# A change to a kernel

A Trainium2 kernel in Tile. Each change is traced through the code before it is run; then its result is given, and at the end why.

## The inputs

From the reference program:

~~~python
kernel_name = 'mk_conv_preact_d2_conv_nchw256_7c378b'
~~~

The reference program's inputs, by name, type and shape:

~~~text
x: float32 [2, 256, 64, 64]
L0_conv_gamma: float32 [256]
L0_conv_beta: float32 [256]
L0_conv_W_in: float32 [1024, 256]
L0_conv_conv_w: float32 [512, 1, 4]
L0_conv_conv_b: float32 [512]
L0_conv_W_xp: float32 [48, 512]
L0_conv_W_dt: float32 [512, 16]
L0_conv_b_dt: float32 [512]
L0_conv_A_log: float32 [512, 16]
L0_conv_D: float32 [512]
L0_conv_W_out: float32 [256, 512]
L0_conv_W1: float32 [1024, 256]
L0_conv_b1: float32 [1024]
L0_conv_W2: float32 [256, 1024]
L0_conv_b2: float32 [256]
L1_conv_qkv_w: float32 [768, 256]
L1_conv_qkv_b: float32 [768]
~~~

## The kernel

This version passes the check below. Parts that the changes do not touch are left out, as marked.

~~~python
import heapq
import itertools
import math
from contextlib import ExitStack
import concourse.bass as bass
import concourse.tile as tile
from concourse import mybir
from concourse._compat import with_exitstack
from concourse.masks import make_identity
F32 = mybir.dt.float32
F32R = mybir.dt.float32r
AF = mybir.ActivationFunctionType
ALU = mybir.AluOpType
AX = mybir.AxisListType
PSUM = bass.MemoryType.PSUM
DRAM = bass.MemoryType.DRAM
P = 128
T = 512
GROUP = 8
HEADS = 8
D = 32
# ... lines 22 to 28 stand in the diff
    out += [small.tile([P, 2], F32, name=f"gn_sc{k}") for k in range(KC)]
# ... lines 30 to 51 stand in the diff
        self.now = 0
        self.waiting = []
    def start(self, slot, gen):
        self.waiting.append([slot, gen])
    def run(self):
        for entry in list(self.waiting):
            if entry[0] <= self.now:
                try:
                    entry[0] = self.now + (next(entry[1]) or 1)
# ... lines 61 to 66 stand in the diff
        self.bufs, self.free = bufs, free
        self.asked = 0
        self.given = []
class Buf:
    def __init__(self, ring=None, parts=1, tile=None):
        self.ring, self.parts, self.tile = ring, parts, tile
        self.left, self.free, self.given = 0, 0.0, False
    def __getitem__(self, part):
        return (self, part)
class Plan:
    HANDOVER = {"PE": 0.22, "ACT": 0.12, "DVE": 0.12, "POOL": 0.12, "SP": 0.2}
    AGAIN = {"PE": 0.0, "ACT": 0.13, "DVE": 0.2, "POOL": 0.13, "SP": 0.0}
    TABLE = 1.4
    TABLES = {"exp": "natural_log_exp_and_others", "gelu": "gelu_and_others", "silu": "silu_and_others"}
    class Task:
        pass
    def __init__(self, nc):
        self.nc = nc
        self.tasks = []
        self.writer, self.readers = {}, {}
    @staticmethod
    def keys(items):
        for item in items:
            if isinstance(item, Buf):
                for part in range(item.parts):
                    yield item, part
            else:
                yield item
    def add(self, engine, due, cost, emit, reads=(), writes=(), tables=(), lands=0.0):
        if engine == "SP" and due < 32:
            cost = min(cost, 0.8)
        task = Plan.Task()
        task.engine, task.due, task.cost, task.emit = engine, due, cost, emit
        task.tables, task.lands, task.at = tables, lands, len(self.tasks)
        deps = set()
        reads, writes = list(self.keys(reads)), list(self.keys(writes))
        for key in reads:
            deps.add(self.writer.get(key))
        for key in writes:
            deps.add(self.writer.get(key))
            deps.update(self.readers.get(key, ()))
        for key in reads:
            self.readers.setdefault(key, []).append(task)
        for key in writes:
# ... lines 111 to 114 left out
        for dep in deps:
            dep.behind.append(task)
        task.bufs = list({id(b): b for b, _ in reads + writes}.values())
# ... lines 118 to 122 left out
        self.tasks.append(task)
    def room(self, task, now):
        taken = {}
        for buf in task.bufs:
# ... lines 127 to 129 left out
            n = taken[ring] = taken.get(ring, -1) + 1
# ... lines 131 to 137 left out
    def order(self):
        waiting = {}
        for task in self.tasks:
            waiting.setdefault(task.engine, [])
            if not task.deps:
                waiting[task.engine].append(task)
# ... lines 144 to 149 left out
        while len(out) < len(self.tasks):
# ... lines 151 to 153 left out
            for engine, tasks in waiting.items():
                if free[engine] > now:
# ... lines 156 to 159 left out
                for task in tasks:
                    if task.ready <= now and task.due <= dues[oldest].due + HORIZON:
                        rank = (task.due + (SWITCH if task.tables and table not in task.tables else 0), task.at)
# ... lines 163 to 168 left out
                out.append(task)
# ... lines 170 to 175 left out
                free[engine] = end
                done = end + task.lands
# ... lines 178 to 180 left out
                for buf in task.new:
                    buf.ring.given.append(buf)
                    buf.given = True
                for buf in task.bufs:
                    buf.left -= 1
                    buf.free = max(buf.free, done + self.HANDOVER[engine])
                    if not buf.left:
                        heapq.heappush(times, buf.free)
                for other in task.behind:
                    other.deps -= 1
                    handover = self.AGAIN if other.engine == engine else self.HANDOVER
                    other.ready = max(other.ready, done + handover[engine])
                    if not other.deps:
                        waiting[other.engine].append(other)
                        heapq.heappush(times, other.ready)
# ... lines 196 to 207 left out
def mamba_stage(ctx, tc, xs, stats_out, consts, w, outs, scratch):
    nc = tc.nc
    ident, gmat, lnmat, eps_t = consts
    IMAGES = len(xs)
    C, L = xs[0].shape
    KC = C // P
# ... lines 214 to 219 left out
    HID = w["W1T"].shape[1]
# ... lines 221 to 228 left out
    wp = ctx.enter_context(tc.tile_pool(name="l0w", bufs=1))
    sb = ctx.enter_context(tc.tile_pool(name="l0s", bufs=2))
    dr = ctx.enter_context(tc.tile_pool(name="l0d", bufs=2, space=DRAM))
    ps = ctx.enter_context(tc.tile_pool(name="l0ps", bufs=2, space=PSUM))
    def ring(name, bufs, n=1, pool=None, rows=P, dtype=F32, free=False):
        return Ring(pool or sb, [rows, T] if n == 1 else [rows, n, T], name, bufs, dtype, free)
    mm = ring("mm", 3, pool=ps, free=True)
# ... lines 236 to 242 left out
    r_da0, r_da1 = ring("da0", 3, pool=sc), ring("da1", 2, pool=ps)
    r_bn, r_dbu1 = ring("bn", 2, pool=ps), ring("dbu1", 2, 2, pool=sc)
    r_h, r_y = ring("h", 5, 2, pool=sc), ring("y", 1, pool=ps)
    r_proj, r_bc = ring("proj", 2), ring("bc", 1, rows=NP, pool=sc)
    r_hid, r_xb = ring("hid", 1, KH), ring("x_back", 1, KC)
    r_gn = Ring(sb, [P, 8], "gn", 2)
    plan = Plan(nc)
    add = plan.add
    def image_tile(x, t):
        return x.rearrange("(k p) l -> p k l", p=P)[:, :, bass.ts(t, T)]
    stats_in = [wp.tile([P, KC, NT, nc.vector.BN_STATS_DIM], F32, name=f"stats_in{b}") for b in range(IMAGES)]
    stats_bufs = [Buf(parts=KC * NT, tile=s) for s in stats_in + stats_out]
    def first(b, t, due):
        xt = Buf(r_h)
        load = lambda: nc.sync.dma_start(xt.tile, image_tile(xs[b], t))
        stats = lambda k: nc.vector.bn_stats(stats_in[b][:, k, t, :], xt.tile[:, k, :])
        if b == 0:
            xt.tile = r_h.make()
            load()
            for k in range(KC):
                stats(k)
            return
        add("SP", due + 8, 0.8, load, [], [xt], lands=3.0)
        for k in range(KC):
            add("DVE", due + 1.5, 0.7, lambda k=k: stats(k), [xt], [stats_bufs[b][k * NT + t]])
    with tc.manual_schedule():
# ... lines 269 to 272 left out
        r_yn.given.append(first_yn)
        nc.sync.dma_start(first_yn.tile, image_tile(xs[0], 0))
    def load_rows(name, src, k):
        t = wp.tile([P, k, src.shape[1]], F32, name=name)
        nc.sync.dma_start(t, src.rearrange("(k p) f -> p k f", p=P))
        return t
    def load_vec(name, src, k):
        t = wp.tile([P, k], F32, name=name)
# ... lines 281 to 284 left out
    conv_w = wp.tile([P, KD, TAPS], F32, name="conv_w")
# ... lines 286 to 290 left out
    neg_a = wp.tile([P, KD, QUAD, NQ], F32, name="neg_a")
# ... lines 292 to 296 left out
    d_vec = load_vec("d_vec", w["D"], KD)
    perm = r_yn.make()[:, 0, 0:P]
    nc.sync.dma_start(perm, w["perm"])
    sum4 = wp.tile([P, PQ], F32, name="sum4")
# ... lines 301 to 303 left out
    nc.scalar.activation(neg_a, neg_a, AF.Exp)
    nc.vector.tensor_scalar_mul(neg_a, neg_a, -1.0)
    diag_d = wp.tile([P, KD, P], F32, name="diag_d")
    for k in range(KD):
        nc.vector.tensor_scalar_mul(diag_d[:, k, :], perm, d_vec[:, k : k + 1])
    taps = wp.tile([P, KD, TAPS, P], F32, name="taps")
# ... lines 310 to 312 left out
    w_dt = wp.tile([NS, 2, DI], F32R, name="w_dt")
    nc.gpsimd.memset(w_dt.bitcast(F32), 0.0)
    pick = wp.tile([NS, NQ, P], F32R, name="pick")
# ... lines 316 to 320 left out
    projs = [wp.tile([NS, T], F32R, name=f"proj{i}") for i in range(2)]
# ... lines 322 to 324 left out
    w_out, w_1, w_2 = (
        wp.tile([P, k, C if name != "w_1" else HID], F32, name=name)
# ... lines 327 to 329 left out
    def load_late():
        nc.sync.dma_start(b_qkv, w["qkv_b"].rearrange("(k p) -> p k", p=P))
        for tile_, name in ((w_out, "W_outT"), (w_1, "W1T"), (w_2, "W2T")):
            nc.sync.dma_start(tile_, w[name].rearrange("(k p) f -> p k f", p=P))
    state = wp.tile([P, IMAGES, KD, QUAD, NQ], F32, name="state")
    nc.vector.memset(state, 0.0)
    halo = wp.tile([P, IMAGES, KD, HALO], F32, name="halo")
# ... lines 337 to 339 left out
    scales = wp.tile([P, IMAGES + 1, KC, 2], F32, name="scales")
    scales_buf = Buf(parts=(IMAGES + 1) * KC, tile=scales)
    stored = [Buf() for _ in range(IMAGES * NT)]
    b_qkv = wp.tile([P, 3 * KC], F32, name="b_qkv")
    def matmul(out, pairs):
        for i, (lhsT, rhs) in enumerate(pairs):
            nc.tensor.matmul(out, lhsT=lhsT, rhs=rhs, start=(i == 0), stop=(i == len(pairs) - 1))
    def group_norm(b, k, due):
        s = Buf(r_gn)
        p1, p2 = Buf(mm), Buf(mm)
# ... lines 350 to 358 left out
        def root():
            nc.scalar.activation(s.tile[:, 5:6], p2.tile[:, 0:1], AF.Ln, bias=eps_t)
            nc.scalar.activation(scales[:, b, k, 1:2], s.tile[:, 5:6], AF.Exp, scale=-0.5)
# ... lines 362 to 366 left out
        add("PE", due, 0.4, lambda: matmul(p1.tile[:, 0:1], [(gmat, s.tile[:, 0:1])]), [s], [p1])
        add("DVE", due + 1, 0.6, spread, [p1], [s])
        add("PE", due - 1.5, 0.4, lambda: matmul(p2.tile[:, 0:1], [(gmat, s.tile[:, 4:5])]), [s], [p2])
        add("ACT", due, 0.6, root, [p2], [s, out], ("exp",))
        add("DVE", due - 7.5, 0.2, shift, [s], [out])
    class Tile:
# ... lines 373 to 375 left out
    def front(i):
# ... lines 377 to 380 left out
        def norm(k):
            y = yn.tile[:, k, :]
            nc.scalar.activation(y, y, AF.Identity, bias=scales[:, b, k, 0:1], scale=scales[:, b, k, 1:2])
# ... lines 384 to 387 left out
        mean = Buf(mm)
        add("PE", due - 40, 1.72, lambda: matmul(mean.tile, [(lnmat, yn.tile[:, k, :]) for k in range(KC)]), [yn], [mean])
        sq = [Buf(r_tmp) for _ in range(KC)]
        var = Buf(mm)
# ... lines 392 to 397 left out
        def rstd():
            nc.scalar.activation(var.tile, var.tile, AF.Ln, bias=eps_t)
            nc.scalar.activation(var.tile, var.tile, AF.Exp, scale=-0.5)
        add("PE", due - 41.5, 1.72, lambda: matmul(var.tile, [(lnmat, s.tile) for s in sq]), sq, [var])
        add("ACT", due - 36.5, 1.19, rstd, [], [var], ("exp",))
        for k in range(KC):
            def scale(k=k):
                y = yn.tile[:, k, :]
                nc.vector.scalar_tensor_tensor(y, y, gamma[:, k : k + 1], var.tile, ALU.mult, ALU.mult)
            def shift(k=k):
                y = yn.tile[:, k, :]
                nc.scalar.activation(y, y, AF.Identity, bias=beta[:, k : k + 1])
            add("DVE", due - 45, 0.66, scale, [var], [yn[k]])
# ... lines 411 to 414 left out
        pp, bc = Buf(mm), Buf(r_bc)
# ... lines 416 to 419 left out
        def halves():
# ... lines 421 to 425 left out
        add("ACT", due - 3, 0.48, lambda: nc.scalar.copy(proj.tile[:NP, :], pp.tile[:NP, :]), [pp], [proj])
        add("ACT", due - 13.5, 0.48, lambda: nc.scalar.copy(bc.tile, pp.tile[:NP, :]), [pp], [bc])
        add("SP", due - 14, 0.4, store_bc, [bc], [d.bc], lands=1.6)
        add("DVE", due - 16, 0.72, halves, [pp, proj], [proj])
# ... lines 430 to 432 left out
    def conv(d, b, k, due):
        px, pc, xm = Buf(mm), Buf(mm), Buf(r_xm, 2)
        h = halo_buf[b * KD + k]
        def project():
            matmul(px.tile, [(w_in[:, c, bass.ts(k, P)], d.yn.tile[:, c, :]) for c in range(KC)])
        def convolve():
            matmul(pc.tile, [(taps[:, k, j, :], xm.tile[:, j : j + T]) for j in range(TAPS)])
        def silu():
            nc.scalar.activation(d.u[k].tile, pc.tile, AF.Silu, bias=conv_b[:, k : k + 1])
        add("PE", due - 10, 1.72, project, [d.yn], [px, xm])
        add("ACT", due - 5, 0.15, lambda: nc.scalar.copy(xm.tile[:, 0:HALO], halo[:, b, k, :]), [h], [xm[0]])
        add("ACT", due + 2, 0.49, lambda: nc.scalar.copy(xm.tile[:, HALO:], px.tile), [px], [xm[1]])
        add("ACT", due + 4, 0.25, lambda: nc.scalar.copy(halo[:, b, k, :], xm.tile[:, T:]), [xm], [h])
        add("PE", due + 4.5, 3.44, convolve, [xm], [pc, d.u[k]])
        add("ACT", due + 0.5, 0.59, silu, [pc], [d.u[k]], ("silu",))
    def softplus(d, k, due):
        pd, dt, lw, w1 = Buf(mm), Buf(r_dt), Buf(r_lw), Buf(r_tmp)
        bias = b_dt[:, k : k + 1]
        d.dt[k], d.dtu[k] = Buf(), Buf()
        def exps():
            nc.scalar.activation(dt.tile, pd.tile, AF.Relu, bias=bias)
            nc.scalar.activation(pd.tile, pd.tile, AF.Abs, bias=bias)
            nc.scalar.activation(pd.tile, pd.tile, AF.Exp, scale=-1.0)
        def logs():
            nc.scalar.activation(lw.tile, pd.tile, AF.Ln, bias=1.0)
            nc.scalar.activation(w1.tile, pd.tile, AF.Identity, bias=1.0)
# ... lines 459 to 463 left out
        add("PE", due - 3.5, 0.5, lambda: matmul(pd.tile, [(w_dt[:, i, bass.ts(k, P)], d.proj.tile) for i in range(2)]), [d.proj], [pd, dt, lw])
# ... lines 465 to 472 left out
    def gate(d, k, due):
        pz, z = Buf(mm), Buf(r_z)
        d.z.append(z)
        def project():
            matmul(pz.tile, [(w_in[:, c, bass.ds(DI + k * P, P)], d.yn.tile[:, c, :]) for c in range(KC)])
        add("PE", due + 7.5, 1.72, project, [d.yn], [pz, z])
        add("ACT", due + 9, 0.5, lambda: nc.scalar.activation(z.tile, pz.tile, AF.Silu), [pz], [z], ("silu",))
    def back(i):
# ... lines 481 to 484 left out
        for m in range(KC):
            po = Buf(mm)
            def project(k, po=po, m=m):
                if k == 0 and b == 0:
                    nc.tensor.matmul(po.tile, lhsT=ident, rhs=yn.tile[:, m, :], start=True, stop=False)
                nc.tensor.matmul(
                    po.tile,
                    lhsT=w_out[:, k, bass.ts(m, P)],
# ... lines 493 to 500 left out
            if b == 0:
                keep = lambda m=m, po=po: nc.scalar.copy(yn.tile[:, m, :], po.tile)
                add("ACT", due + 2 * m + 8.5, 0.49, keep, [po], [yn[m]])
# ... lines 504 to 509 left out
        for f in range(KH):
            ph = Buf(mm)
            def up(f=f, ph=ph):
                matmul(ph.tile, [(w_1[:, c, bass.ts(f, P)], yn.tile[:, c, :]) for c in range(KC)])
            def gelu(f=f, ph=ph):
                nc.scalar.activation(hid.tile[:, f, :], ph.tile, AF.Gelu, bias=b_1[:, f : f + 1])
            add("PE", due + 5 + 1.5 * f + 0.5, 1.72, up, [yn], [ph, hid if f == 0 else hid[f]])
            add("ACT", due + 6 + 1.5 * f - 6.5, 0.59, gelu, [ph], [hid[f]], ("gelu",))
        for m in range(KC):
            acc = Buf(mm)
            def down(f, acc=acc, m=m):
# ... lines 521 to 524 left out
                for f in (f, f + 1):
                    nc.tensor.matmul(
                        acc.tile, lhsT=w_2[:, f, bass.ts(m, P)], rhs=hid.tile[:, f, :], start=False, stop=(f == KH - 1)
# ... lines 528 to 532 left out
            def end(m=m, acc=acc):
                x = xt.tile[:, m, :]
                if b == 0:
                    nc.scalar.activation(x, acc.tile, AF.Identity, bias=b_2[:, m : m + 1])
                else:
                    nc.vector.scalar_tensor_tensor(x, acc.tile, b_2[:, m : m + 1], x, ALU.add, ALU.add)
            def stats(m=m):
# ... lines 540 to 544 left out
            add("DVE", due + 25 + 4 * m - 0.5, 0.61, stats, [xt[m]], [stats_bufs[IMAGES + b][m * NT + t]])
        store = lambda: nc.sync.dma_start(image_tile(outs[b], t), xt.tile)
        add("SP", due + 29.5, 1.7, store, [xt], [stored[b * NT + t]], lands=3.3)
    def qkv(b, t, due):
        hid = Buf(r_hid, KH)
        halves = [hid[5], hid[6]]
        def flat(a, n):
            return hid.tile[:, a : a + n, :].rearrange("p a t -> p (a t)")
        def weights(c, at, n):
            return flat(0, 3)[:, c * 3 * C + at : c * 3 * C + at + n]
        def load_weights(c):
            nc.sync.dma_start(weights(c, 0, 3 * C), w["qkv_wT"][c * P : (c + 1) * P, :])
        def load():
            nc.sync.dma_start(hid.tile[:, 3:5, :], image_tile(outs[b], t))
        def norm(k):
            x = hid.tile[:, 3 + k, :]
            sc = scales[:, IMAGES + b, k, :]
            nc.scalar.activation(x, x, AF.Identity, bias=sc[:, 0:1], scale=sc[:, 1:2])
# ... lines 563 to 568 left out
        for n, (i, m) in enumerate(((1, 0), (1, 1), (0, 0), (0, 1))):
            pm = Buf(mm)
            def project(i=i, m=m, pm=pm):
                matmul(pm.tile, [(weights(c, i * C + m * P, P), hid.tile[:, 3 + c, :]) for c in range(KC)])
            def high(i=i, m=m, pm=pm):
                bias = b_qkv[:, i * KC + m : i * KC + m + 1]
                nc.scalar.activation(hid.tile[:, 5, :].bitcast(F32R), pm.tile, AF.Identity, bias=bias)
            def low(i=i, m=m, pm=pm):
                bias = b_qkv[:, i * KC + m : i * KC + m + 1]
                nc.vector.scalar_tensor_tensor(
                    hid.tile[:, 6, :].bitcast(F32R), pm.tile, bias, hid.tile[:, 5, :], ALU.add, ALU.subtract
# ... lines 580 to 584 left out
            at = due + 3 + 2.2 * n
            add("PE", at - 3, 1.72, project, [hid[k] for k in range(5)], [pm, *halves])
            add("ACT", at - 6, 0.59, high, [pm], [hid[5]])
            add("DVE", at - 4.5, 0.66, low, [pm, hid[5]], [hid[6]])
            add("SP", at - 6, 1.7, store, halves, [], lands=3.3)
        for j in range(0, T // P, 2):
            pv = Buf(mm)
            def project(j=j, pv=pv):
                for n in range(2):
                    rows = bass.ts(j + n, P)
                    matmul(pv.tile[:, bass.ts(n, C)], [(hid.tile[:, 3 + c, rows], weights(c, 2 * C, C)) for c in range(KC)])
# ... lines 596 to 602 left out
            at = due + 4 + 2.2 * j
            add("PE", at + 0.5, 1.72, project, [hid[k] for k in range(5)], [pv, hid[7]])
            add("ACT", at - 5.5, 0.49, lambda pv=pv: nc.scalar.copy(hid.tile[:, 7, :], pv.tile), [pv], [hid[7]])
            add("SP", at - 9, 1.0, store, [hid[7]], [], lands=2.5)
    class Step:
# ... lines 608 to 613 left out
    def pooled(pair):
        return pair * 11 % 16 < 11
    def load_rep(g, src, rep, at, quarter):
        def load():
            rows = src.tile.rearrange("(c j) t -> c (j t)", j=QUAD)[:, quarter * T : (quarter + 2) * T]
            nc.sync.dma_start(rep.tile[:, at : at + 2, :], rows.unsqueeze(1).to_broadcast([PQ, QUAD, 2 * T]))
        add("SP", g - 5.5, 1.7, load, [src], [rep[at], rep[at + 1]], lands=3.3)
    def load_row(g, ring_, at):
        i, _, qd, _ = where(g)
        row = Buf(ring_)
        def load():
            src = tiles[i].bc.tile[at + qd * QUAD : at + (qd + 1) * QUAD, :]
# ... lines 626 to 628 left out
    def step(g):
# ... lines 630 to 641 left out
        if k == 0 and quarter == 0:
            d.b.append(load_row(g, r_b, 0))
            d.c.append(load_row(g, r_c, N))
# ... lines 645 to 652 left out
        def decay(j):
            scale = neg_a[:, k, quarter + j, qd : qd + 1]
            nc.scalar.activation(da[j].tile, dt.tile[:, j, :], AF.Exp, scale=scale)
# ... lines 656 to 667 left out
        def keep():
            nc.scalar.copy(state[:, b, k, quarter : quarter + 2, qd : qd + 1], h.tile[:, :, T - 1 : T])
# ... lines 670 to 681 left out
        add("ACT", g - 13, 0.1, keep, [h], [state_buf[at] for at in states])
# ... lines 683 to 688 left out
        pair = [steps.pop(g - 1), steps.pop(g)]
        def add_up():
            if qd == 0:
                nc.tensor.matmul(y.tile, lhsT=diag_d[:, k, :], rhs=d.u[k].tile, start=True, stop=False)
            for j in range(QUAD):
                nc.tensor.matmul(
                    y.tile[j * PQ : (j + 1) * PQ, :],
                    lhsT=sum4,
                    rhs=pair[j // 2].h.tile[:, j % 2, :],
# ... lines 698 to 700 left out
        add("PE", g - 2, 1.92 if qd == 0 else 1.06, add_up, [s.h for s in pair] + ([d.u[k]] if qd == 0 else []), [y])
        if qd == NQ - 1:
            add("DVE", g + 8, 0.58, lambda: nc.vector.tensor_mul(d.z[k].tile, y.tile, d.z[k].tile), [y], [d.z[k]])
# ... lines 704 to 711 left out
    for i, d in enumerate(tiles):
# ... lines 713 to 728 left out
class Scratch:
    def __init__(self, pool, groups, L):
        self.qk = pool.tile([groups, 2, L // T, 2, D, 4, T], F32, name="qk_dram")
        self.v = pool.tile([groups, P, L // P, P], F32, name="v_dram")
        self.x = pool.tile([groups, P, L], F32, name="x_dram")
    def image(self, b):
        return self.x[b * KG : (b + 1) * KG].rearrange("g c t -> (g c) t")
def load_stack(queue, dst, src, which):
    src = src.rearrange("s c h t -> s c (h t)")
    dst = dst.rearrange("p h t -> p (h t)").bitcast(F32)
    for i in range(2):
        if which:
            queue.dma_start(dst[2 * i * D : 2 * (i + 1) * D, :], src.rearrange("s c x -> (s c) x"))
        else:
            for j in range(2):
                queue.dma_start(dst[(2 * i + j) * D : (2 * i + j + 1) * D, :], src[i])
@with_exitstack
def attention(ctx, tc, stats, consts, w, outs, scratch, range_t):
    nc = tc.nc
    ident, gmat, _, eps_t = consts
    C, L = outs[0].shape
    KC = C // P
    NT = L // T
    NC = L // P
    SCALE = 1.0 / math.sqrt(D)
    p2 = ctx.enter_context(tc.tile_pool(name="l1p2", bufs=2))
    wp = ctx.enter_context(tc.tile_pool(name="l1w", bufs=1))
    ps_s = ctx.enter_context(tc.tile_pool(name="l1pss", bufs=1, space=PSUM))
    ps_o = ctx.enter_context(tc.tile_pool(name="l1pso", bufs=1, space=PSUM))
    b_qkv = wp.tile([P, 3 * KC], F32, name="b_qkv")
    nc.sync.dma_start(b_qkv, w["qkv_b"].rearrange("(k p) -> p k", p=P))
    ones = wp.tile([P, D], F32, name="ones")
    nc.gpsimd.memset(ones, 1.0)
    v = wp.tile([P, NC, C], F32, name="v")
    kp = ctx.enter_context(tc.tile_pool(name="l1k", bufs=NT))
    ep = ctx.enter_context(tc.tile_pool(name="l1e", bufs=3))
    ec = ctx.enter_context(tc.tile_pool(name="l1c", bufs=2))
    p1 = ctx.enter_context(tc.tile_pool(name="l1p1", bufs=1))
    p3 = ctx.enter_context(tc.tile_pool(name="l1p3", bufs=2))
    kq = ctx.enter_context(tc.tile_pool(name="l1kq", bufs=1))
    w_qkv = wp.tile([P, KC, 3 * C], F32, name="w_qkv")
# ... lines 770 to 785 stand in the diff
    xn = {}
    def load_x(t):
        if t >= NT:
            return
        if t < 2:
            if t == 0:
                xn["q"] = p2.tile([P, 4, T], F32R, name="q").bitcast(F32)
            xn[t] = xn["q"][:, KC * t : KC * t + KC, :]
        else:
            if t % 2 == 0:
                xn["e"] = ep.tile([P, 4, T], F32, name="e")
            at = KC * (t % 2)
            xn[t] = xn["e"][:, at : at + KC, :]
        nc.sync.dma_start(xn[t], scratch.image(1).rearrange("(k p) l -> p k l", p=P)[:, :, bass.ts(t, T)])
    def normalise(t):
        for c in range(KC):
            nc.vector.tensor_scalar(
# ... lines 803 to 839 stand in the diff
                project(t, 1)
                side.run()
            if t + 1 < NT:
                normalise(t + 1)
            project(t, 0)
            side.run()
            if t == NT - 1:
                image.ahead()
            project_values(t)
            side.run()
            load_x(t + 2)
            if t == 1:
                image.load_queries(0)
            if 0 < t <= FIRST:
                image.load_keys(0, t - 1)
        for t in range(FIRST, NT):
            image.load_keys(0, t)
    def image(b):
        x, out = scratch.image(b), outs[b]
        keys, queries = {}, {}
        def load_keys(g, t, queue=nc.sync):
            k = keys[g, t] = (kq if g and t == 0 else kp).tile([P, 4, T], F32R, name="k")
            load_stack(queue, k, scratch.qk[b * KG + g, 1, t], 1)
        def load_queries(i, queue=nc.sync):
            if i < KG * NT:
                g, t = divmod(i, NT)
                q = queries[i] = p2.tile([P, 4, T], F32R, name="q")
                load_stack(queue, q, scratch.qk[b * KG + g, 0, t], 0)
        def load_prepared():
            def load_values(g, t, queue=nc.sync):
                cs = bass.ts(t, T // P)
                queue.dma_start(v[:, cs, g * P : (g + 1) * P], scratch.v[b * KG + g, :, cs, :])
            load_queries(0, nc.scalar)
            load_keys(0, 0, nc.scalar)
            load_values(0, 0, nc.scalar)
            for t in range(1, NT):
                load_keys(0, t)
                load_values(0, t)
            for g in range(1, KG):
                for t in range(NT):
                    load_values(g, t)
        class Slot:
            pass
        S = KG * NT * NC
        K = S // 2
# ... lines 885 to 890 stand in the diff
            single, first, second, three = ORDERS[k % 2]
            low = min(three)
            places = [(0, 2, single)]
# ... lines 894 to 916 stand in the diff
                todo[s] = Slot()
                at = place(c)
                if c == 0 or at == 1 and c > 1:
                    todo[s].chunk = todo.pop("chunk", None) or chunk()
# ... lines 921 to 933 stand in the diff
            return c if c < 4 else 1 + (c - 4) % 3
        def sum_chunk(s, out):
            terms = todo[s].chunk.rearrange("p q h t k -> p (h t) q k")
            nc.vector.tensor_reduce(out, terms, AX.XY, ALU.add)
        def values(k):
            for s in (2 * k, 2 * k + 1):
                i, c = divmod(s, NC)
                g = i // NT
                if c == 0:
                    tiles[i].po = ps_o.tile([P, T], F32, name="po")
                for h in range(4):
                    nc.tensor.matmul(
                        tiles[i].po[h * D : (h + 1) * D, :],
                        lhsT=v[:, c, g * P + h * D : g * P + (h + 1) * D],
                        rhs=todo[s].e[h],
                        start=(c == 0),
                        stop=(c == NC - 1),
                    )
        def last(i):
            return b == 1 and i == KG * NT - 1
        def add_up(s):
            i, c = divmod(s, NC)
            tile_ = tiles[i]
            eb = todo[s].e2
            if last(i) and c >= NC - 2:
                return
            if c == 0:
                tile_.acc_p = p3.tile([P, 2, T], F32, name="acc_p")
                tile_.eb0 = eb
                return
            acc_p = tile_.acc_p
            if c == 1:
                nc.gpsimd.tensor_add(acc_p, tile_.eb0, eb)
            elif c in SHARED:
                if c == SHARED[0]:
                    tile_.acc_2 = p1.tile([P, T], F32, name="acc_2")
                    nc.vector.tensor_copy(tile_.acc_2, eb[:, 0, :])
                else:
                    nc.vector.tensor_add(tile_.acc_2, tile_.acc_2, eb[:, 0, :])
                nc.gpsimd.tensor_add(acc_p[:, 1, :], acc_p[:, 1, :], eb[:, 1, :])
            else:
                nc.gpsimd.tensor_add(acc_p, acc_p, eb)
        def finish(i):
            g, t = divmod(i, NT)
            d = tiles[i]
            cols = bass.ts(t, T)
            po = p1.tile([P, T], F32, name="po_sb")
            terms = [todo[i * NC + NC - 1].chunk[:, 0, :, :, k] for k in range(2)]
            acc = p1.tile([P, 2, T], F32, name="acc_sb")
            nc.vector.tensor_add(acc, terms[0], terms[1])
            nc.vector.tensor_copy(po, d.po)
            res = p3.tile([P, T], F32, name="res")
            nc.sync.dma_start(res, x[g * P : (g + 1) * P, cols])
# ... lines 987 to 998 stand in the diff
            r = sums
            for j in range(T // P):
                nc.vector.reciprocal(r[:, bass.ts(j, P)], sums[:, bass.ts(j, P)])
                yield 2
            nc.gpsimd.tensor_mul(po, po, r)
            yield 2
            bias = b_qkv[:, 2 * KC + g : 2 * KC + g + 1]
            nc.vector.scalar_tensor_tensor(res, po, bias, res, ALU.add, ALU.add)
            nc.sync.dma_start(out[g * P : (g + 1) * P, cols], res)
            nc.vector.tensor_reduce(range_t[:, 1, at : at + 1], r, AX.X, ALU.max)
        def end():
            i = KG * NT - 1
            g, t = divmod(i, NT)
# ... lines 1012 to 1018 stand in the diff
            terms += [[d.acc_p[:, 0, :], d.acc_2, before.e[2], slot.e[2]]]
            terms += [[d.acc_p[:, 1, :], before.e[3], slot.e[3]]]
            def sum_up(rounds):
# ... lines 1022 to 1046 stand in the diff
            while k <= K or b == 1 and side.waiting:
                side.phase = k
                for s in (2 * k, 2 * k + 1) if k < K else ():
                    i, c = divmod(s, NC)
                    if c == 0:
                        if k > 0 or b == 0:
                            tiles[i] = Slot()
                        load_queries(i + 1)
                    if i % NT == NT - 1 and i < KG * NT - 1 and c % (T // P) == 0:
                        load_keys(i // NT + 1, c * P // T)
                    if b == 1 and 1 <= i <= KG:
                        nc.sync.dma_start(scratch.v[b * KG + i - 1, :, c, :], v[:, c, (i - 1) * P : i * P])
                    if b == 0 and s == S - 24:
                        load_x(0)
                        load_x(1)
                    if b == 0 and s == S - 14:
                        normalise(0)
                if k < K and (k > 0 or b == 0):
                    exponentials(k)
                if b == 0 and k == K:
                    project(0, 1)
                if 0 < k <= K:
                    ending = end() if b == 1 and k == K else iter(())
                    next(ending, None)
                    values(k - 1)
                    next(ending, None)
                    if k % (NC // 2) == 0 and not last(k // (NC // 2) - 1):
                        side.start(side.now, finish(k // (NC // 2) - 1))
                for _ in range(2):
                    side.run()
                phase_logits(k + 1)
                k += 1
        def ahead():
            tiles[0] = Slot()
            phase_logits(0)
            exponentials(0)
        this = Slot()
        this.load_queries, this.load_keys = load_queries, load_keys
        this.ahead, this.phase_logits, this.run = ahead, phase_logits, run
        if b == 0:
            this.load = load_prepared
        return this
    with tc.manual_schedule():
        nc.scalar.preload_act_table_set(Plan.TABLES["exp"])
# ... lines 1091 to 1097 stand in the diff
        images[1].run()
@with_exitstack
def out_of_range(ctx, tc, range_t):
    nc = tc.nc
    pool = ctx.enter_context(tc.tile_pool(name="range", bufs=1))
    ps = ctx.enter_context(tc.tile_pool(name="range_ps", bufs=1, space=PSUM))
    all_rows = pool.tile([P, 1], F32, name="all_rows")
    nc.vector.memset(all_rows, 1.0)
    top = pool.tile([P, 2], F32, name="range_top")
    nc.vector.tensor_reduce(top, range_t, AX.X, ALU.max)
    bad = pool.tile([P, 2], F32, name="range_bad")
    nc.vector.tensor_scalar(bad, top, 1e25, None, ALU.is_gt)
    count = ps.tile([1, 2], F32, name="range_count")
    nc.tensor.matmul(count, lhsT=all_rows, rhs=bad, start=True, stop=True)
    flag = pool.tile([1, 1], F32, name="range_flag")
    nc.vector.tensor_reduce(flag, count, AX.X, ALU.max)
    nc.vector.tensor_scalar_min(flag, flag, 1.0)
    flag_i = pool.tile([1, 1], mybir.dt.int32, name="range_flag_i")
    nc.vector.tensor_copy(flag_i, flag)
    return nc.values_load(flag_i[0:1, 0:1], min_val=0, max_val=1)
@with_exitstack
def attention_any_range(ctx, tc, consts, w, out, scratch):
    nc = tc.nc
    ident = consts[0]
    groups, _, L = scratch.x.shape
    B, C, _ = out.shape
    NT = L // T
    NC = L // P
    SCALE = 1.0 / math.sqrt(D)
    out = out.rearrange("b (g c) t -> (b g) c t", c=P)
    p1 = ctx.enter_context(tc.tile_pool(name="g1", bufs=1))
    p2 = ctx.enter_context(tc.tile_pool(name="g2", bufs=2))
    ps = ctx.enter_context(tc.tile_pool(name="gps", bufs=2, space=PSUM))
    bv = p1.tile([P, B, KG], F32, name="g_bv")
    for b in range(B):
        nc.sync.dma_start(bv[:, b, :], w["qkv_b"][2 * C : 3 * C].rearrange("(g c) -> c g", c=P))
    ones = p1.tile([P, D], F32, name="g_ones")
    nc.vector.memset(ones, 1.0)
    with tc.For_i(0, groups, 1) as g:
        k = p1.tile([P, NT, 4, T], F32R, name="g_k")
        for t in range(NT):
            load_stack(nc.sync, k[:, t], scratch.qk[bass.ds(g, 1), 1, t].rearrange("o s c h t -> (o s) c h t"), 1)
        v = p1.tile([P, NC, P], F32, name="g_v")
        nc.sync.dma_start(v, scratch.v[bass.ds(g, 1)].rearrange("o p s c -> (o p) s c"))
        bias = p1.tile([P, 1], F32, name="g_bias")
        nc.vector.tensor_copy(bias, bv.rearrange("p b g -> p (b g)")[:, bass.ds(g, 1)])
        with tc.For_i(0, NT, 1) as t:
            q = p1.tile([P, 4, T], F32R, name="g_q")
            load_stack(nc.sync, q, scratch.qk[bass.ds(g, 1), 0, bass.ds(t, 1)].rearrange("o n s c h t -> (o n s) c h t"), 0)
            o = p1.tile([P, T], F32, name="g_o")
            x = p1.tile([P, T], F32, name="g_x")
            nc.sync.dma_start(x, scratch.x[bass.ds(g, 1), :, bass.ds(t * T, T)].rearrange("o c t -> (o c) t"))
            for h in range(4):
                def logits(c):
                    s = ps.tile([P, T], F32, name="g_s")
# ... lines 1153 to 1158 left out
                high = ps.tile([P, T], F32, name="g_high")
                for i in range(T // P):
                    tr = ps.tile([P, P], F32, name="g_tr")
                    nc.tensor.transpose(tr, top[:, bass.ts(i, P)], ident)
                    col = p2.tile([P, 1], F32, name="g_col")
                    nc.vector.tensor_reduce(col, tr, AX.X, ALU.max)
                    wide = p2.tile([P, P], F32, name="g_wide")
                    nc.vector.tensor_copy(wide, col.to_broadcast([P, P]))
                    nc.tensor.matmul(high[:, bass.ts(i, P)], lhsT=wide, rhs=ident, start=True, stop=True)
                nc.vector.tensor_copy(top, high)
                po = ps.tile([2 * D, T], F32, name="g_po", bufs=1)
                for c in range(NC):
                    e = p2.tile([P, T], F32, name="g_e")
                    nc.vector.tensor_sub(e, logits(c), top)
                    nc.scalar.activation(e, e, AF.Exp, scale=SCALE)
                    for i, lhsT in enumerate((v[:, c, h * D : (h + 1) * D], ones)):
                        nc.tensor.matmul(
                            po[i * D : (i + 1) * D, :], lhsT=lhsT, rhs=e, start=(c == 0), stop=(c == NC - 1)
                        )
                r = p2.tile([D, T], F32, name="g_r")
                nc.vector.reciprocal(r, po[D : 2 * D, :])
                nc.vector.tensor_mul(o[h * D : (h + 1) * D, :], po[0:D, :], r)
            nc.vector.scalar_tensor_tensor(o, o, bias, x, ALU.add, ALU.add)
            nc.sync.dma_start(out[bass.ds(g, 1), :, bass.ds(t * T, T)].rearrange("o c t -> (o c) t"), o)
@with_exitstack
def conv_preact_kernel(ctx: ExitStack, tc: tile.TileContext, x: bass.AP, w: dict, out: bass.AP):
    nc = tc.nc
    B, C, L = x.shape
    KC = C // P
    NT = L // T
    const = ctx.enter_context(tc.tile_pool(name="const", bufs=1))
    ident = const.tile([P, P], F32, name="ident")
    make_identity(nc, ident)
    gmat = const.tile([P, P], F32, name="gmat")
    nc.sync.dma_start(gmat, w["group_mean"])
    lnmat = const.tile([P, P], F32, name="lnmat")
    nc.vector.memset(lnmat, 1.0 / C)
    eps_t = const.tile([P, 1], F32, name="eps_t")
    nc.vector.memset(eps_t, EPS)
    consts = (ident, gmat, lnmat, eps_t)
# ... lines 1199 to 1206 left out
def kernel(**inputs):
# ... lines 1208 to 1210 left out
    given = {n: np.asarray(a) for n, a in inputs.items()}
    B, C, H, W = given["x"].shape
    arrays = {"x": given["x"].reshape(B, C, H * W)}
    for name in ("gamma", "beta", "conv_w", "conv_b", "b_dt", "D", "b1", "b2"):
# ... lines 1215 to 1219 left out
    qkv = np.arange(3 * C).reshape(3 * KG, 4, D)
    qkv[: 2 * KG] = qkv[: 2 * KG].transpose(0, 2, 1).reshape(2 * KG, 4, D)
    for name in ("qkv_wT", "qkv_b"):
        arrays[name] = arrays[name][..., qkv.reshape(-1)]
    arrays["group_mean"] = np.kron(np.eye(P // GROUP), np.ones((GROUP, GROUP))).astype(np.float32) / GROUP
# ... lines 1225 to 1227 left out
    arrays["sum4"] = np.kron(np.eye(P // QUAD), np.ones((QUAD, 1))).astype(np.float32)
# ... lines 1229 to 1237 left out
    arrays = {n: np.ascontiguousarray(a) for n, a in arrays.items()}
    nc = bacc.Bacc("TRN2", target_bir_lowering=False, num_devices=1)
    aps = {
        n: nc.dram_tensor(f"in_{n}", a.shape, mybir.dt.from_np(a.dtype), kind="ExternalInput").ap()
        for n, a in arrays.items()
    }
    out = nc.dram_tensor("out", (B, C, H * W), F32, kind="ExternalOutput").ap()
    with tile.TileContext(nc) as tc:
        conv_preact_kernel(tc, aps.pop("x"), aps, out)
    r = run_bass_kernel_spmd(nc, [{f"in_{n}": a for n, a in arrays.items()}], core_ids=[0])
    return r.results[0]["out"].reshape(B, C, H, W)
~~~

## The check

Each version is built for the chip and then run in the instruction-level simulator with its race detector on. The run must end, and the outputs must be finite and agree with the reference within bounds. A version can fail by a data race, a semaphore race, a deadlock, NaN or inf, wrong values, a read of memory that it has not written, or a refusal by the build. The simulator fills memory that was never written with NaN and refuses most reads of bytes that still belong to an earlier tile. Tile gives a tile its slot at its first write; tiles of one tag take their slots in the order in which the code first writes them, while other ready work may be reordered; a deadlock over slots is found when the kernel is built.

## Change 1, to the kernel above

~~~diff
--- before.py
+++ after.py
@@ -22,7 +22,7 @@
 QUAD = 4
 KG = HEADS * D // P
 EPS = 1e-5
-def group_norm_scales(nc, small, psum_tile, stats, gmat, eps_t, out):
+def group_norm_scales(nc, small, psum, stats, gmat, eps_t, out):
     KC = stats.shape[1]
     mv = [small.tile([P, 2], F32, name=f"gn_mv{k}") for k in range(KC)]
     e = [small.tile([P, 2], F32, name=f"gn_e{k}") for k in range(KC)]
@@ -30,22 +30,24 @@
     for k in range(KC):
         nc.vector.bn_aggr(mv[k], stats[:, k, :, :].rearrange("p a s -> p (a s)"))
     yield 4
-    ps = psum_tile()
+    ps, log, bank = psum()
     for k in range(KC):
-        nc.tensor.matmul(ps[:, k : k + 1], lhsT=gmat, rhs=mv[k][:, 0:1], start=True, stop=True)
+        mm = nc.tensor.matmul(ps[:, k : k + 1], lhsT=gmat, rhs=mv[k][:, 0:1], start=True, stop=True)
+        log.note(mm, "pe", [bank], True)
     for k in range(KC):
-        nc.scalar.copy(out[k][:, 0:1], ps[:, k : k + 1])
+        log.note(nc.scalar.copy(out[k][:, 0:1], ps[:, k : k + 1]), "act", [bank], False)
     yield 2
     for k in range(KC):
         nc.vector.tensor_sub(e[k][:, 0:1], mv[k][:, 0:1], out[k][:, 0:1])
         nc.vector.tensor_mul(e[k][:, 1:2], e[k][:, 0:1], e[k][:, 0:1])
         nc.vector.tensor_add(e[k][:, 1:2], e[k][:, 1:2], mv[k][:, 1:2])
     yield 4
-    ps = psum_tile()
+    ps, log, bank = psum()
     for k in range(KC):
-        nc.tensor.matmul(ps[:, k : k + 1], lhsT=gmat, rhs=e[k][:, 1:2], start=True, stop=True)
+        mm = nc.tensor.matmul(ps[:, k : k + 1], lhsT=gmat, rhs=e[k][:, 1:2], start=True, stop=True)
+        log.note(mm, "pe", [bank], True)
     for k in range(KC):
-        nc.scalar.activation(e[k][:, 0:1], ps[:, k : k + 1], AF.Ln, bias=eps_t)
+        log.note(nc.scalar.activation(e[k][:, 0:1], ps[:, k : k + 1], AF.Ln, bias=eps_t), "act", [bank], False)
         nc.scalar.activation(out[k][:, 1:2], e[k][:, 0:1], AF.Exp, scale=-0.5)
 class Slots:
     def __init__(self):
@@ -61,6 +63,30 @@
                 except StopIteration:
                     self.waiting.remove(entry)
         self.now += 1
+class Banks:
+    def __init__(self, tc, tile_, name):
+        self.tc, self.tile, self.name = tc, tile_, name
+        self.written, self.read = {}, {}
+    def note(self, made, engine, banks, writes):
+        ins = made.ins
+        need = []
+        for b in banks:
+            last = self.written.get(b)
+            if last and last[0] != engine:
+                need.append(last[1])
+            need += [r for e, r in self.read.get(b, {}).items() if e != engine]
+        for other in ("pe", "act", "dve"):
+            if other != engine:
+                self.tc.declare_no_dep(ins, group=self.name + other, keep=need, reason="other banks")
+        for n in need:
+            info = mybir.DependencyInfo(mybir.DependencyClass.Sync, mybir.DependencyReason.DATA)
+            self.tc.add_manual_dep(ins, n.name, info, reason="same bank")
+        self.tc.add_to_no_dep_group(self.name + engine, ins)
+        for b in banks:
+            if writes:
+                self.written[b], self.read[b] = (engine, ins), {}
+            else:
+                self.read.setdefault(b, {})[engine] = ins
 class Ring:
     def __init__(self, pool, shape, name, bufs, dtype=F32, free=False):
         self.make = lambda: pool.tile(shape, dtype, name=name, tag=name, bufs=bufs)
@@ -770,16 +796,14 @@
     gn = []
     side = Slots()
     banks = ps_s.tile([P, 7, T], F32, name="s")
+    log = Banks(tc, banks, "s_")
     pairs = itertools.cycle((0, 2, 4))
-    def s_pair():
-        k = next(pairs)
-        return banks[:, k : k + 2, :]
     ORDERS = (
         (0, (5, 6), (3, 4), (1, 2, 0)),
         (3, (5, 6), (0, 1), (2, 4, 3)),
     )
     def spare():
-        return banks[:, 1 if side.phase % 2 else 4, :]
+        return 1 if side.phase % 2 else 4
     def chunk():
         return ec.tile([P, 2, 2, T, 2], F32, name="chunk")
     FIRST = 3
@@ -803,37 +827,43 @@
                 xn[t][:, c, :], xn[t][:, c, :], gn[c][:, 0:1], gn[c][:, 1:2], ALU.subtract, ALU.mult
             )
     def project(t, i):
-        pm = s_pair()
+        bank = next(pairs)
+        pm = banks[:, bank : bank + 2, :]
         for m in range(KC):
             for c in range(KC):
-                nc.tensor.matmul(
+                mm = nc.tensor.matmul(
                     pm[:, m, :],
                     lhsT=w_qkv[:, c, bass.ds(i * C + m * P, P)],
                     rhs=xn[t][:, c, :],
                     start=(c == 0),
                     stop=(c == KC - 1),
                 )
+                log.note(mm, "pe", [bank + m], True)
         halves = chunk().rearrange("p q h t k -> p q (h t k)").rearrange("p q (m t) -> p q m t", t=T)
         for m in range(KC):
             bias = b_qkv[:, i * KC + m : i * KC + m + 1]
-            nc.scalar.activation(halves[:, 0, m, :].bitcast(F32R), pm[:, m, :], AF.Identity, bias=bias)
-            nc.vector.scalar_tensor_tensor(
+            high = nc.scalar.activation(halves[:, 0, m, :].bitcast(F32R), pm[:, m, :], AF.Identity, bias=bias)
+            log.note(high, "act", [bank + m], False)
+            low = nc.vector.scalar_tensor_tensor(
                 halves[:, 1, m, :].bitcast(F32R), pm[:, m, :], bias, halves[:, 0, m, :], ALU.add, ALU.subtract
             )
+            log.note(low, "dve", [bank + m], False)
             nc.sync.dma_start(scratch.qk[KG + m, i, t].rearrange("s c h t -> (c h) s t"), halves[:, :, m, :])
     def project_values(t):
-        pm = s_pair()
-        flat = pm.rearrange("p a t -> p (a t)")
+        bank = next(pairs)
+        flat = banks[:, bank : bank + 2, :].rearrange("p a t -> p (a t)")
         for j in range(T // P):
             for c in range(KC):
-                nc.tensor.matmul(
+                mm = nc.tensor.matmul(
                     flat[:, bass.ts(j, C)],
                     lhsT=xn[t][:, c, bass.ts(j, P)],
                     rhs=w_qkv[:, c, 2 * C : 3 * C],
                     start=(c == 0),
                     stop=(c == KC - 1),
                 )
-        nc.scalar.copy(v[:, bass.ts(t, T // P), :].rearrange("p s c -> p (s c)"), flat)
+                log.note(mm, "pe", [bank + j * C // T], True)
+        copy = nc.scalar.copy(v[:, bass.ts(t, T // P), :].rearrange("p s c -> p (s c)"), flat)
+        log.note(copy, "act", [bank, bank + 1], False)
     def prepare(image):
         for t in range(NT):
             if t > 0:
@@ -885,6 +915,7 @@
         SHARED = [c for c in range(8, NC) if c % 8 in (0, 2, 4, 5, 6)]
         todo = {}
         tiles = {}
+        phases = {}
         def phase_logits(k):
             if k >= K:
                 return
@@ -894,23 +925,28 @@
             places += [(0, h, first[h]) for h in range(2)]
             places += [(1, h, second[h]) for h in range(2)]
             places += [((0, 3), (1, 2), (1, 3))[bank - low] + (bank,) for bank in three]
-            for late, h, bank in places:
+            for n, (late, h, bank) in enumerate(places):
+                if n == 7:
+                    e = phases[k] = ep.tile([P, 4, T], F32, name="e")
+                    exponential(e[:, 0, :], single, 1)
                 i, c = divmod(2 * k + late, NC)
                 kt, kj = divmod(c * P, T)
-                nc.tensor.matmul(
+                mm = nc.tensor.matmul(
                     banks[:, bank, :],
                     lhsT=keys[i // NT, kt][:, h, kj : kj + P],
                     rhs=queries[i][:, h, :],
                     start=True,
                     stop=True,
                 )
-        def exponential(e, ps):
-            nc.scalar.activation(e, ps, AF.Exp, scale=SCALE)
+                log.note(mm, "pe", [bank], True)
+        def exponential(e, bank, n):
+            ps = banks[:, bank, :] if n == 1 else banks[:, bank : bank + n, :]
+            done = nc.scalar.activation(e, ps, AF.Exp, scale=SCALE)
+            log.note(done, "act", range(bank, bank + n), False)
         def exponentials(k):
             single, first, second, three = ORDERS[k % 2]
             low = min(three)
-            e = ep.tile([P, 4, T], F32, name="e")
-            exponential(e[:, 0, :], banks[:, single, :])
+            e = phases.pop(k)
             for late, pair in enumerate((first, second)):
                 s = 2 * k + late
                 c = s % NC
@@ -921,13 +957,13 @@
                 else:
                     todo[s].chunk = todo[s - 1].chunk
                 terms = todo[s].chunk[:, at // 2, :, :, at % 2]
-                exponential(terms, banks[:, pair[0] : pair[0] + 2, :])
+                exponential(terms, pair[0], 2)
                 todo[s].e2 = e[:, 2 * late : 2 * late + 2, :]
                 todo[s].e = [terms[:, 0, :], terms[:, 1, :], e[:, 2 * late, :], e[:, 2 * late + 1, :]]
                 if at == 3 and not (last(s // NC) and c == NC - 2):
                     todo["chunk"] = chunk()
                     sum_chunk(s, todo["chunk"].rearrange("p q h t k -> p q (h t) k")[:, 0, :, 0])
-            exponential(e[:, 1:4, :], banks[:, low : low + 3, :])
+            exponential(e[:, 1:4, :], low, 3)
             for s in (2 * k, 2 * k + 1):
                 add_up(s)
         def place(c):
@@ -987,12 +1023,15 @@
             yield 2
             nc.vector.tensor_add(d.acc_p[:, 0, :], d.acc_p[:, 0, :], d.acc_2)
             yield 2
-            ps = spare()
+            bank = spare()
             for h in range(4):
                 part = acc[:, h, :] if h < 2 else d.acc_p[:, h - 2, :]
-                nc.tensor.matmul(ps[h * D : (h + 1) * D, :], lhsT=ones, rhs=part, start=True, stop=True)
+                mm = nc.tensor.matmul(
+                    banks[h * D : (h + 1) * D, bank, :], lhsT=ones, rhs=part, start=True, stop=True
+                )
+                log.note(mm, "pe", [bank], True)
             sums = p1.tile([P, T], F32, name="sums")
-            nc.scalar.copy(sums, ps)
+            log.note(nc.scalar.copy(sums, banks[:, bank, :]), "act", [bank], False)
             yield 2
             at = b * KG * NT + i
             nc.vector.tensor_reduce(range_t[:, 0, at : at + 1], sums, AX.X, ALU.max)
@@ -1012,7 +1051,8 @@
             d = tiles[i]
             res = p3.tile([P, T], F32, name="res")
             nc.sync.dma_start(res, x[g * P : (g + 1) * P, bass.ts(t, T)])
-            ps = spare()
+            bank = spare()
+            ps = banks[:, bank, :]
             nc.scalar.activation(res, res, AF.Identity, bias=b_qkv[:, 2 * KC + g : 2 * KC + g + 1])
             before, slot = todo[S - 2], todo[S - 1]
             terms = [[before.chunk[:, k // 2, h, :, k % 2] for k in range(4)] + [slot.e[h]] for h in range(2)]
@@ -1022,25 +1062,26 @@
                 for n in rounds:
                     for h in range(4):
                         if n < len(terms[h]):
-                            nc.tensor.matmul(
+                            mm = nc.tensor.matmul(
                                 ps[h * D : (h + 1) * D, :],
                                 lhsT=ones,
                                 rhs=terms[h][n],
                                 start=(n == 0),
                                 stop=(n + 1 == len(terms[h])),
                             )
+                            log.note(mm, "pe", [bank], True)
             sum_up(range(1))
             yield
             sum_up(range(1, 5))
             r = p1.tile([P, T], F32, name="sums")
             for j in range(T // P):
-                nc.vector.reciprocal(r[:, bass.ts(j, P)], ps[:, bass.ts(j, P)])
+                log.note(nc.vector.reciprocal(r[:, bass.ts(j, P)], ps[:, bass.ts(j, P)]), "dve", [bank], False)
             po = p1.tile([P, T], F32, name="po_sb")
             nc.vector.tensor_mul(po, d.po, r)
             nc.gpsimd.tensor_add(res, po, res)
             nc.sync.dma_start(out[g * P : (g + 1) * P, bass.ts(t, T)], res)
             at = b * KG * NT + i
-            nc.vector.tensor_reduce(range_t[:, 0, at : at + 1], ps, AX.X, ALU.max)
+            log.note(nc.vector.tensor_reduce(range_t[:, 0, at : at + 1], ps, AX.X, ALU.max), "dve", [bank], False)
             nc.vector.tensor_reduce(range_t[:, 1, at : at + 1], r, AX.X, ALU.max)
         def run():
             k = 0
@@ -1091,7 +1132,7 @@
         images = [image(b) for b in range(2)]
         images[0].load()
         nc.sync.dma_start(w_qkv, w["qkv_wT"].rearrange("(k p) f -> p k f", p=P))
-        side.start(0, group_norm_scales(nc, wp, spare, stats[1], gmat, eps_t, gn))
+        side.start(0, group_norm_scales(nc, wp, lambda: (banks[:, spare(), :], log, spare()), stats[1], gmat, eps_t, gn))
         images[0].phase_logits(0)
         images[0].run()
         prepare(images[1])
~~~

### Trace

**Step 1. The diff in order.**
- `group_norm_scales`: takes `psum()` returning (slice, log, bank); logs its PE matmuls and ACT reads.
- New class `Banks`: per bank, the last write and the last read per engine. It calls `declare_no_dep`, `add_manual_dep` and `add_to_no_dep_group`.
- `banks` (7 PSUM banks, tag "s") gets `log`; `s_pair` goes; `spare()` returns an index.
- `project`, `project_values`: the same pairs 0/2/4, now logged.
- `phases`; `phase_logits` takes the `ep` tile "e" and emits the single-bank exponential before matmul n == 7. `exponentials` pops that tile.
- `finish`, `end`: logged accesses to the spare bank.
- The call of `group_norm_scales`: a lambda.

**Step 2. Does `note` order every conflict on one bank?**
Only PE writes `banks`. A PE write takes as `need` the last ACT and DVE read of the bank, then clears the reads. A reader takes the last PE matmul and any other engine's read, so ACT against DVE is covered as well. Keeping only the last matmul suffices, because the Trainium skill's page on TensorE states that MATMULs start and complete in program order. ScalarE and VectorE queues are strict FIFO, so the last read per engine stands for the earlier ones. When a second PE write follows, the first has already waited for the readers.

**Step 3. Is any access to `banks` not logged?**
The accesses are two matmul groups and two kinds of ACT read in the group norm; matmul, `high` and `low` in `project`; matmul and `copy` in `project_values`; logits and exponentials; the matmul and copy of `finish`; `sum_up`, `reciprocal` and `tensor_reduce` over `ps` in `end`. Each has a note. `tensor_mul(po, d.po, r)` reads `ps_o`, another tile.

**Step 4. Are the bank numbers right?**
`project` writes `pm[:, m, :]`, which is bank + m. In `project_values` C = 256 and T = 512, so `j * C // T` gives 0, 0, 1, 1 for j = 0..3, matching 256-column pieces of a two-bank run. The copy logs both. `exponential(terms, pair[0], 2)` covers (5,6), (3,4) or (0,1), and `low, 3` covers 0–2 or 2–4. The lambda calls `spare()` twice, with no change of `side.phase` between.

**Step 5. The new place of the single exponential.**
`places` has 1 + 2 + 2 + 3 = 8 entries, so n == 7 is the last. For even k, single is bank 0 and the last of `(1, 2, 0)` is bank 0 again; for odd k, both are 3. The sequence is: matmul (0,2) into bank 0, exponential of bank 0 into `e[:, 0, :]`, matmul (0,3) into bank 0. The last matmul's note finds the ACT read and waits. The older text read the single bank after all eight matmuls, so its e[0] held the second logits in that bank. That it passed suggests bounds loose enough for it; the new order gives the intended head 2 either way.

**Step 6. Can the earlier `e` starve the ring of 3?**
At iteration k, `phase_logits(k + 1)` writes e(k+1) and needs e(k-2) back. Its readers are values(k-2), emitted in iteration k-1, and `add_up`, emitted with `exponentials(k-2)`; `eb0` is used at c == 1 of the same phase. All precede it. Around `prepare`, `xn["e"]` is last read by `project_values(NT - 1)`; `ahead` takes e(0), and e(1) comes only in `run`. At the end `phase_logits(K)` returns at once, so `before.e` and `slot.e` stay. Every wait points backwards in program order, so no cycle forms.

**Step 7. Does a pop miss?**
Image 0: `phase_logits(0)` is called before `run`, then each k+1 before `exponentials(k+1)`. Image 1: `ahead` fills and pops 0, `run` skips k = 0 and emits 1 next. `phases` is per image. `exponential` is defined before any call reaches it.

**Step 8. Could the no-dep groups drop a dependency through SBUF?**
Suppose the declaration drops all edges between two logged instructions outside `need`.
- `low` reads `halves[:, 0, m, :]` written by `high`: `high` is the ACT read on the same bank, hence in `need`.
- `end`: `sum_up` reads `before.chunk` and `slot.e`, written by logged exponentials. Round 0 reads `acc_p` (Pool) and the chunk sum (DVE), neither logged. Rounds 1–4 come after `values(K - 1)`, unlogged matmuls on the same PE queue that read every e and chunk slice of the last phase; `values(K - 2)` did so for c = NC-4 and NC-3. The queue has already waited.
- Exponentials writing a slot that held `xn["e"]`, read by logged project matmuls: each first waits for a logits matmul issued later on PE.
- `high` in a chunk slot whose former reader was a logged `low`: the unlogged store DMA read both halves after `low`, and `high` waits for that DMA.
- Group norm: second matmuls read `e[k]` from unlogged DVE ops; `Ln` writing `e[k]` waits for PE on the same bank.
- "sums": the DVE reciprocal in `end` follows DVE reads of the earlier copy's result.
Each edge has a substitute.

**Step 9. Spare bank and side work.**
At k = K (even) the spare is bank 4. `end` accumulates over one yield with only `values` between, which writes `ps_o`; `side.run` comes after the second `next`. A later `finish` matmul there would wait for the logged DVE reduce; here none follows, since `finish` is not started for the last tile. In `finish`, matmuls and copy share one step without a yield.

**Step 10. The builder calls.**
`add_manual_dep(ins, n.name, info, reason=...)` has the documented form. The body of `declare_no_dep` is not printed and the Trainium skill does not say how it works; nothing shown makes it refuse. No space is added.

**Step 11. Weighing.**
No fault was found. The riskiest new access is `sum_up` in `end` reading exponentials whose ACT edge may be dropped; `values(k - 1)`, emitted between the two `next(ending, None)` calls, closes it. What remains is the unseen helper behaviour. The version is expected to pass.

Verdict before the run: it passes the check (chance of passing: 82 in 100).

### Result

The version passed the check. It also gave the right result on a Trainium2 chip.

## Why change 1 passed

A near version failed with a data race:

~~~text
PsumBankConflict: PSUM bank conflict (core 0): DVE READ(s_13835) and the earlier Activation READ(s_13835) both use PSUM bank 0, partitions 0-31, and nothing orders them: the earlier instruction is Activation instruction #3626 and engine DVE is only synchronized with Activation instructions through #3624.
Prior Instruction I-20836 : ACT Activation wait:S[PE_49]>=7370 out=[dt.float32r@chunk_20835_set:[[4096, 128], [1, 512]]] in=[dt.float32@s_13835_set:[[3584, 128], [1, 512]], dt.float32@b_qkv_13811_set+2:[[6, 128], [1, 1]], 1, 0] func=ActivationFunctionType.Identity  update:S[Activation_49]++1
[cut]
~~~

From that version to this one:

~~~diff
--- before.py
+++ after.py
@@ -75,6 +75,5 @@
             if last and last[0] != engine:
                 need.append(last[1])
-            if writes:
-                need += [r for e, r in self.read.get(b, {}).items() if e != engine]
+            need += [r for e, r in self.read.get(b, {}).items() if e != engine]
         for other in ("pe", "act", "dve"):
             if other != engine:
~~~

`project` has two engines read one PSUM bank in turn: `high` on ACT, then `low` on DVE. The Trainium skill's PSUM page counts read against read by ScalarE and VectorE on one bank and quadrant as a collision, so the pair needs an edge. `note` calls `declare_no_dep` with `keep=need`, so `need` must hold the edge itself. In this version `need += [r for e, r in self.read.get(b, {}).items() if e != engine]` runs for every access, so `low` keeps and re-adds its edge on `high`.

The near version ran that line only under `if writes:`, and `low` passes False. Its `need` then held only the PE matmul. The message shows this: DVE READ and the earlier Activation READ on bank 0, with DVE synchronized only through #3624 while the read is #3626. The printed ACT instruction is an Identity with bias from `b_qkv`, writing a float32r `chunk`, which is `high`. The DVE reader is not printed, but it is `low`: the only other DVE reads of `banks` are those of `end`, which use the spare bank, 1 or 4. `low` also reads `halves[:, 0, m, :]`, which `high` writes. Even that SBUF edge was dropped, so the re-added read is its only protection.

The moved exponential stays safe because the eighth matmul's note finds the ACT read of the single bank.

The trace in hindsight. The forecast was right. Step 2 decided it: it states that a reader takes "any other engine's read, so ACT against DVE is covered as well", the very line the near version restricted. Step 8 saw that `low` depends on `high` only through `need`. Steps 8 and 10 rested on a guess about `declare_no_dep`, whose body is not printed; the near version's message fits the supposition that edges outside `need` go, and the pass settles the doubt that the builder might refuse the calls. Step 5's remark that the older text read the second logits in the single bank holds against the printed order, but that loose bounds explain its passing is a guess that no printed number tests.

To carry over. When a change replaces automatic dependencies by a hand-kept log per PSUM bank, check that a reader is also ordered behind another engine's read of the same bank, not only behind the last write. Check too which SBUF edges between the same instructions the log must now carry.
